# Start-up layer-norm and hi/lo split of the first node tiles in a hand-synchronised GNN kernel

A Trainium2 kernel in raw Bass, reviewed for correctness before it was run.

## The reference

~~~python
import numpy as np
import jax
import jax.numpy as jnp
def _softmax(x, axis=-1):
    return jax.nn.softmax(x, axis=axis)
def _gelu(x):
    return jax.nn.gelu(x, approximate=True)
def _silu(x):
    return jax.nn.silu(x)
def _sigmoid(x):
    return jax.nn.sigmoid(x)
def _layernorm(x, axis=-1, eps=1e-05):
    m = jnp.mean(x, axis=axis, keepdims=True)
    v = jnp.var(x, axis=axis, keepdims=True)
    return (x - m) / jnp.sqrt(v + eps)
def _scatter_add(tgt, idx, src, axis=0):
    return tgt.at[idx].add(src)
def _segment_sum(src, seg, n):
    return jax.ops.segment_sum(src, seg, n)
kernel_name = 'mk_adj_preln_d1_adj_r2_568cc6'
def setup_inputs(seed: int=0):
    np.random.seed(seed)
    _w = jnp.asarray
    def _rec_inputs():
        import jax
        import jax.numpy as jnp
        _gk = jax.random.key(seed)
        x = 7.22e-05 + 1 * jax.random.normal(jax.random.fold_in(_gk, 1), (4096, 256), jnp.float32)
        _a = jax.random.bernoulli(jax.random.fold_in(_gk, 2), 0.000488281, (4096, 4096))
        _a = jnp.logical_or(_a, jnp.eye(4096, dtype=bool))
        _af = _a.astype(jnp.float32)
        _af = _af * jax.random.uniform(jax.random.fold_in(_gk, 3), (4096, 4096), jnp.float32, 0.05, 1)
        adj = _af
        return (x, adj)
    x, adj = _rec_inputs()
    def _L0_gnn_setup():
        import jax, jax.numpy as jnp
        import numpy as np
        N = 8192
        F_IN = 256
        F_OUT = 256
        key = jax.random.key(seed)
        k = jax.random.split(key, 6)
        h = jax.random.normal(k[0], (N, F_IN), dtype=jnp.float32)
        adj = jax.random.uniform(k[1], (N, N), dtype=jnp.float32)
        W_neigh = jax.random.normal(k[2], (F_OUT, F_IN), dtype=jnp.float32) * (1.0 / np.sqrt(F_IN))
        b_neigh = jax.random.normal(k[3], (F_OUT,), dtype=jnp.float32) * 0.01
        W_self = jax.random.normal(k[4], (F_OUT, F_IN), dtype=jnp.float32) * (1.0 / np.sqrt(F_IN))
        b_self = jax.random.normal(k[5], (F_OUT,), dtype=jnp.float32) * 0.01
        return {'h': h, 'adj': adj, 'W_neigh': W_neigh, 'b_neigh': b_neigh, 'W_self': W_self, 'b_self': b_self}
    _L0_gnn_all = _L0_gnn_setup()
    _L0_gnn_in = {k: v for k, v in _L0_gnn_all.items() if k in ('W_neigh', 'b_neigh', 'W_self', 'b_self')}
    del _L0_gnn_all
    return {'x': x, 'adj': adj, 'L0_gnn_W_neigh': _L0_gnn_in['W_neigh'], 'L0_gnn_b_neigh': _L0_gnn_in['b_neigh'], 'L0_gnn_W_self': _L0_gnn_in['W_self'], 'L0_gnn_b_self': _L0_gnn_in['b_self']}
def reference(x, adj, L0_gnn_W_neigh, L0_gnn_b_neigh, L0_gnn_W_self, L0_gnn_b_self):
    import jax
    import jax.numpy as jnp
    def _L0_gnn_ref(h, adj, W_neigh, b_neigh, W_self, b_self):
        import jax, jax.numpy as jnp
        import numpy as np
        N = 8192
        F_IN = 256
        F_OUT = 256
        deg = jnp.sum(adj, axis=1, keepdims=True) + 1e-05
        adj_norm = adj / deg
        h_neigh = adj_norm @ h
        out = h_neigh @ W_neigh.T + b_neigh + h @ W_self.T + b_self
        return jax.nn.relu(out)
    h = jnp.maximum(_layernorm(x, axis=-1), 0.0)
    x = x + _L0_gnn_ref(h, adj, L0_gnn_W_neigh, L0_gnn_b_neigh, L0_gnn_W_self, L0_gnn_b_self)
    return x
_drawn_inputs = setup_inputs
def setup_inputs(seed=0):
    import zlib
    import numpy as np
    out = dict(_drawn_inputs(seed))
    spreads = {}
    factors = {'L0_gnn_b_neigh': 8.0, 'L0_gnn_b_self': 8.0}
    for name, (base, spread) in spreads.items():
        noise = np.random.default_rng([zlib.crc32(name.encode()), seed]).standard_normal(out[name].shape)
        drawn = base * np.exp(spread * noise) if base else spread * noise
        out[name] = jnp.asarray(drawn.astype(out[name].dtype))
    for name, factor in factors.items():
        out[name] = (out[name] * factor).astype(out[name].dtype)
    return out
~~~

## The kernel before

This version failed with a data race:

~~~text
RaceCondition: Single-core race (core 0)
READ(h_row) without proper synchronization with prior op WRITE(h_row) which is DVE instruction #18, but this READ is only synchronized with DVE instructions through #17.
Prior Instruction I-1492 : DVE TensorScalarPtr wait:S[rstd_step_done]>=2 out=[dt.float32@h_row_set+256:[[1024, 128], [1, 256]]] in=[dt.float32@x_sb_set+256:[[8192, 128], [1, 256]], dt.float32@mv_set+2:[[64, 128], [1, 1]], dt.float32@rstd_set+1:[[32, 128], [1, 1]]] op0=AluOpType.subtract reverse0=False op1=AluOpType.mult reverse1=False apply_transpose=False is_tensor_scalar_addr=False is_scalar_tensor_tensor=False is_tensor_tensor_scan=False negate_second_output=False  update:S[first_tiles_scaled]++1
Current Instruction I-1494 : DVE TensorScalarPtr wait:S[first_tiles_h_hi]>=2 out=[dt.float32r@h_lo_set+256:[[8192, 128], [1, 256]]] in=[dt.float32@h_row_set+256:[[1024, 128], [1, 256]], 0, dt.float32@h_hi_set+256:[[8192, 128], [1, 256]]] op0=AluOpType.max reverse0=False op1=AluOpType.subtract reverse1=False apply_transpose=False is_tensor_scalar_addr=False is_scalar_tensor_tensor=True is_tensor_tensor_scan=False negate_second_output=False  update:S[h_lo_ready]++1
~~~

~~~python
from contextlib import ExitStack
import concourse.bass as bass
from concourse import mybir
P = 128
ALU = mybir.AluOpType
ACT = mybir.ActivationFunctionType
AX = mybir.AxisListType
F32 = mybir.dt.float32
F32R = mybir.dt.float32r
LN_EPS = 1e-5
DEG_EPS = 1e-5
RAW = 6
RING = 4
UJ = 2
UI = 4
WARM = 34
def gnn_layer(nc, x, adj, wn, ws, bn, bs, out):
    _, T, F = x.shape
    Q, U, _, _, _ = adj.shape
    KC = F // P
    R = UI * P
    S = Q * U
    assert U * UJ == T and Q * UI == T and F == 2 * P and Q % 2 == 0 and Q == 8 and U == 16
    order = [(s % 2, s // 2) for s in range(2 * U - 4)] + [(q, u) for q in range(2) for u in range(U - 2, U)]
    order += [(s // U, s % U) for s in range(2 * U, S)]
    last_unit = [max(s for s in range(S) if order[s][0] == q) for q in range(Q)]
    PAIRS = T // 2
    by_dma = [(0, u) for u in (0, 1, 3, 5, 7, 9, 11)] + [(1, u) for u in (0, 1, 2, 4, 6, 8, 10)]
    dma_from = [5, 8, 11, 15, 18, 22, 25, 28, 30, 33, 35, 38, 40, 43]
    by_vector = [order[s] not in by_dma for s in range(S)]
    vector_added = [sum(by_vector[:s + 1]) for s in range(S)]
    first_added = [min(s for s in range(S) if order[s][0] == q and by_vector[s]) for q in range(Q)]
    turn_at = [32, 44, 58, 68, 78] + [16 * q + 8 for q in range(5, Q)]
    own_at = [36, 48, 61, 71, 81] + [16 * q + 11 for q in range(5, Q)]
    weigh_at = [38, 53, 63, 73, 83] + [16 * (q + 1) + 2 for q in range(5, Q)]
    degrees_at = [w + 1 for w in weigh_at[:-1]]
    product_at = [31, 42, 57] + [last_unit[q] + 3 for q in range(3, Q)]
    fold_at = [30, 33] + [last_unit[q] + 1 for q in range(2, Q - 1)]
    halves_at = [(32, 35), (50, 51)]
    flip_at = [37, 52] + [last_unit[q] + 2 for q in range(2, Q - 1)]
    runs_at = [38, 53] + [last_unit[q] + 3 for q in range(2, Q - 1)]
    norm_at = [0, 0, 1, 2] + [2 * p - 5 for p in range(4, PAIRS)]
    make_at = [0, 2, 3] + [2 * p - 2 for p in range(3, PAIRS - 1)] + [2 * PAIRS - 5]
    split_at = [0, 2, 3] + [2 * p - 1 for p in range(3, PAIRS - 1)] + [2 * PAIRS - 4]
    with ExitStack() as ctx:
        def sb(name, shape, dt=F32):
            return ctx.enter_context(nc.sbuf_tensor(name, shape, dt))
        def sem(name):
            return ctx.enter_context(nc.semaphore(name))
        x_sb = sb("x_sb", [P, T, F])
        h_hi = sb("h_hi", [P, T, F], F32R)
        h_lo = sb("h_lo", [P, T, F], F32R)
        adj_raw = sb("adj_raw", [P, RAW, UJ, R])
        adj_hi = sb("adj_hi", [P, RING, UJ, R], F32R)
        adj_lo = sb("adj_lo", [P, RING, UJ, R], F32R)
        h_row = sb("h_row", [P, 2, 2, F])
        w_hi = sb("w_hi", [P, KC, 2, F], F32R)
        w_lo = sb("w_lo", [P, KC, 2, F], F32R)
        p_hi = sb("p_hi", [P, KC, R], F32R)
        p_lo = sb("p_lo", [P, KC, R], F32R)
        ht_hi = sb("ht_hi", [P, KC, R], F32R)
        ht_lo = sb("ht_lo", [P, KC, R], F32R)
        own = sb("own", [P, UI, F])
        total = sb("total", [P, 2, UJ, R])
        total_dma = sb("total_dma", [P, 2, UJ, R])
        sums = sb("sums", [P, 2, R])
        fold = sb("fold", [P, P])
        in_quarter = sb("in_quarter", [P, UI, 4])
        part = sb("part", [P, R // 32])
        picked = sb("picked", [P, UI, 4])
        ident = sb("ident", [P, P])
        b_sum = sb("b_sum", [P, 1, F])
        stats = sb("stats", [P, T, 6])
        mv = sb("mv", [P, T, 2])
        rstd = sb("rstd", [P, T])
        shift = sb("shift", [P, T])
        consts = sb("consts", [P, 3, 2])
        deg = sb("deg", [P, 3, UI])
        w_raw = own[:, :, :].rearrange("p (k w) f -> p k w f", w=2)
        b_raw = sums[:, 0, :].rearrange("p (b f) -> p b f", b=2)
        banks = ctx.enter_context(nc.psum_tensor("banks", [P, 8, 512], F32))
        s_x = [sem(f"x_pair_loaded{n}") for n in range(PAIRS)]
        s_x1 = sem("x_second_tile_loaded")
        s_w = sem("w_loaded")
        s_b = sem("b_loaded")
        s_raw = [sem(f"adj_raw_loaded{r}") for r in range(RAW)]
        s_warm = sem("warm_zeroed")
        s_var = sem("first_tiles_variances")
        s_first = sem("first_tiles_offsets")
        s_y = sem("first_tiles_scaled")
        s_hhi0 = sem("first_tiles_h_hi")
        s_hlo0 = sem("first_tile_h_lo")
        s_hi0 = sem("first_half_unit_hi")
        s_lo0 = sem("first_half_unit_lo")
        s_zero = sem("ident_zeroed")
        s_ident = sem("ident_ready")
        s_fold = sem("fold_step_done")
        s_quarter = sem("in_quarter_ready")
        s_flipped = sem("sums_flipped")
        s_part = sem("part_sums_ready")
        s_consts = sem("consts_ready")
        s_whi = sem("w_hi_ready")
        s_wlo = sem("w_lo_ready")
        s_bsum = sem("b_sum_ready")
        s_stats = sem("stats_done")
        s_mv = sem("mv_done")
        s_rstd = sem("rstd_step_done")
        s_minus = sem("minus_means_ready")
        s_norm = sem("norm_ready")
        s_h = sem("h_pair_ready")
        s_hhi = sem("h_hi_ready")
        s_hlo = sem("h_lo_ready")
        s_hi = sem("adj_hi_ready")
        s_lo = sem("adj_lo_ready")
        s_add = sem("unit_added")
        s_dadd = [sem(f"unit_added_by_dma{q}") for q in range(2)]
        s_used = sem("adj_unit_used")
        s_half = sem("first_feature_half_complete")
        s_upper = sem("last_block_upper_rows_complete")
        s_phi = sem("p_hi_ready")
        s_plo = sem("p_lo_ready")
        s_again = sem("h_again_ready")
        s_turned = sem("h_turned")
        s_hthi = sem("ht_hi_ready")
        s_htlo = sem("ht_lo_ready")
        s_own = sem("own_product_done")
        s_owned = sem("own_product_taken")
        s_ownb = sem("own_with_bias")
        s_folded = sem("total_folded")
        s_both = sem("dma_half_joined")
        s_sums = sem("degree_sums_joined")
        s_summed = sem("degrees_summed")
        s_deg = sem("degree_step_done")
        s_rdeg = sem("rdeg_ready")
        s_weighed = sem("weighed")
        s_joined = sem("rows_joined")
        s_relu = sem("relu_ready")
        s_final = sem("rows_final")
        s_last = sem("last_rows_joined")
        s_tail = [sem(f"last_rows_final{b}") for b in range(UI)]
        s_out = sem("out_stored")
        MAIN = [[0, 1], [2, 3]]
        SMALL = [4, 5]
        TURNED = [6, 7]
        SUMMED = 7
        TAIL = [4, 5, 0, 1]
        block = ctx.enter_context(nc.Block())
        @block.sync
        def _(sp):
            def load_x(p):
                sp.dma_start(x_sb[:, 2 * p:2 * p + 2, :], x[:, 2 * p:2 * p + 2, :]).then_inc(s_x[p], 16)
            def load_unit(s):
                q, u = order[s]
                if s >= RAW:
                    old = s - RAW
                    sp.wait_ge(s_hi, old + 1)
                    sp.wait_ge(s_lo, old + 1)
                    if by_vector[old]:
                        sp.wait_ge(s_add, vector_added[old])
                sp.dma_start(adj_raw[:, s % RAW, :, :], adj[q, u, :, :, :]).then_inc(s_raw[s % RAW], 16)
            def store_rows(q):
                rows = slice(q * UI, (q + 1) * UI)
                sp.wait_ge(s_final, q + 1)
                sp.dma_start(out[:, rows, :], x_sb[:, rows, :]).then_inc(s_out, 16)
            sp.dma_start(x_sb[:, 0, :], x[:, 0, :]).then_inc(s_x[0], 16)
            for s in range(S):
                load_unit(s)
                if s in (2, 3, 4):
                    load_x(s)
                if s >= 7 and s % 2 == 1 and (s + 3) // 2 < PAIRS:
                    load_x((s + 3) // 2)
                if s == 9:
                    sp.dma_start(w_raw[:, :, 0, :], wn).then_inc(s_w, 16)
                if s == 11:
                    sp.dma_start(w_raw[:, :, 1, :], ws).then_inc(s_w, 16)
                if s == 13:
                    sp.dma_start(b_raw[:, 0, :], bn.broadcast_to([P, F])).then_inc(s_b, 16)
                    sp.dma_start(b_raw[:, 1, :], bs.broadcast_to([P, F])).then_inc(s_b, 16)
                for q in range(Q - 1):
                    if s == weigh_at[q] + 12:
                        store_rows(q)
            for b in (0, 1, 3):
                row = slice((Q - 1) * UI + b, (Q - 1) * UI + b + 1)
                sp.wait_ge(s_tail[b], 1)
                sp.dma_start(out[:, row, :], x_sb[:, row, :]).then_inc(s_out, 16)
            sp.wait_ge(s_out, 16 * (Q - 1 + UI))
        @block.gpsimd
        def _(pool):
            def norm(p):
                cols = slice(2 * p, 2 * p + 2)
                pool.wait_ge(s_mv, p + 2)
                nc.gpsimd.tensor_tensor(rstd[:, cols], mv[:, cols, 1], consts[:, 0, :], ALU.add).then_inc(s_rstd, 1)
                pool.wait_ge(s_rstd, 2 * p)
                nc.gpsimd.tensor_tensor(rstd[:, cols], rstd[:, cols], consts[:, 1, :], ALU.pow).then_inc(s_rstd, 1)
                nc.gpsimd.tensor_tensor(shift[:, cols], mv[:, cols, 0], consts[:, 2, :], ALU.mult).then_inc(s_minus, 1)
                pool.wait_ge(s_rstd, 2 * p + 1)
                pool.wait_ge(s_minus, p - 1)
                nc.gpsimd.tensor_tensor(shift[:, cols], shift[:, cols], rstd[:, cols], ALU.mult).then_inc(s_norm, 1)
            def add_unit(n):
                q, u = by_dma[n]
                prior = sum(by_dma[m][0] == q for m in range(n))
                pool.wait_ge(s_used, dma_from[n])
                if prior >= 1:
                    pool.wait_ge(s_dadd[q], 16 * prior)
                    pool.dma_start(total_dma[:, q, :, :], adj[q, u, :, :, :], accum_op=ALU.add).then_inc(s_dadd[q], 16)
                else:
                    pool.dma_start(total_dma[:, q, :, :], adj[q, u, :, :, :]).then_inc(s_dadd[q], 16)
            def make_fold():
                nc.gpsimd.memset(fold[:, :], 0.0).then_inc(s_fold, 1)
                for n, d in enumerate(range(-96, 128, 32)):
                    pool.wait_ge(s_fold, n + 1)
                    nc.gpsimd.affine_select(out=fold[:, :], in_=fold[:, :], compare_op=ALU.not_equal, fill=1.0,
                                            base=d, pattern=[[-1, P]], channel_multiplier=1).then_inc(s_fold, 1)
            def add_bias(q):
                pool.wait_ge(s_owned, q + 1)
                if q == 0:
                    pool.wait_ge(s_bsum, 1)
                nc.gpsimd.tensor_tensor(own[:, :, :], own[:, :, :], b_sum[:, :, :].broadcast_to([P, UI, F]), ALU.add) \
                  .then_inc(s_ownb, 1)
            def add_x(q):
                rows = slice(q * UI, (q + 1) * UI)
                pool.wait_ge(s_relu, q + 1)
                nc.gpsimd.tensor_tensor(x_sb[:, rows, :], x_sb[:, rows, :], own[:, :, :], ALU.add).then_inc(s_final, 1)
            nc.gpsimd.memset(ident[:, :], 0.0).then_inc(s_zero, 1)
            for n, value in enumerate((LN_EPS, -0.5, -1.0)):
                nc.gpsimd.memset(consts[:, n, :], value).then_inc(s_consts, 1)
            pool.wait_ge(s_consts, 3)
            for n, cols in enumerate((slice(0, 1), slice(1, 2), slice(2, 4))):
                pool.wait_ge(s_var, n + 1)
                nc.gpsimd.tensor_tensor(rstd[:, cols], rstd[:, cols], consts[:, 1, 0:cols.stop - cols.start], ALU.pow) \
                  .then_inc(s_rstd, 1)
            pool.wait_ge(s_zero, 1)
            nc.gpsimd.affine_select(out=ident[:, :], in_=ident[:, :], compare_op=ALU.not_equal, fill=1.0,
                                    base=0, pattern=[[-1, P]], channel_multiplier=1).then_inc(s_ident, 1)
            for s in range(S):
                for p in range(2, PAIRS):
                    if s == norm_at[p]:
                        norm(p)
                if s == 30:
                    make_fold()
                for n in range(len(by_dma)):
                    if s == dma_from[n] + 3:
                        add_unit(n)
                for q in range(Q):
                    if s == own_at[q] + 5 and q < Q - 1:
                        add_bias(q)
                    if s == weigh_at[q] + 7 and q < Q - 1:
                        add_x(q)
            add_bias(Q - 1)
        @block.scalar
        def _(act):
            def split_unit(s):
                act.wait_ge(s_raw[s % RAW], 16 * (s // RAW + 1))
                if s >= RING:
                    act.wait_ge(s_used, s - RING + 1)
                nc.scalar.activation(adj_hi[:, s % RING, :, :], adj_raw[:, s % RAW, :, :], ACT.Copy).then_inc(s_hi, 1)
            def normalise(t, slot):
                return nc.scalar.activation(slot, x_sb[:, t, :], ACT.Relu, bias=shift[:, t:t + 1], scale=rstd[:, t:t + 1])
            def make_h(p):
                if p == 1:
                    act.wait_ge(s_first, 3)
                else:
                    act.wait_ge(s_norm, p - 1)
                    act.wait_ge(s_hlo, p - 1)
                normalise(2 * p, h_row[:, p % 2, 0, :])
                normalise(2 * p + 1, h_row[:, p % 2, 1, :]).then_inc(s_h, 1)
            def first_split(a):
                act.wait_ge(s_first, a + 1)
                normalise(a, h_hi[:, a, :]).then_inc(s_hhi0, 1)
            def first_half_unit(a):
                act.wait_ge(s_raw[0], 16)
                nc.scalar.activation(adj_hi[:, 0, a, :], adj_raw[:, 0, a, :], ACT.Copy).then_inc(s_hi0 if a == 0 else s_hi, 1)
            def split_h(p):
                act.wait_ge(s_h, p)
                nc.scalar.activation(h_hi[:, 2 * p:2 * p + 2, :], h_row[:, p % 2, :, :], ACT.Copy).then_inc(s_hhi, 1)
            def make_h_again(q, t):
                if q == 0:
                    act.wait_ge(s_hlo, T // 2)
                else:
                    act.wait_ge(s_turned, 2 * q)
                normalise(q * UI + t, h_row[:, t // 2, 0, :])
                normalise(q * UI + t + 1, h_row[:, t // 2, 1, :]).then_inc(s_again, 1)
            def turned_high(q):
                if q >= 1:
                    act.wait_ge(s_own, 2 * q)
                for k in range(KC):
                    act.wait_ge(s_turned, 2 * q + k + 1)
                    nc.scalar.activation(ht_hi[:, k, :], banks[:, TURNED[k], :], ACT.Copy).then_inc(s_hthi, 1)
            def take_own(q):
                act.wait_ge(s_own, 2 * q + 2)
                if q >= 1:
                    act.wait_ge(s_final, q)
                nc.scalar.activation(own[:, 0:2, :], banks[:, SMALL[0], :].rearrange("p (t f) -> p t f", t=2), ACT.Copy)
                nc.scalar.activation(own[:, 2:4, :], banks[:, SMALL[1], :].rearrange("p (t f) -> p t f", t=2), ACT.Copy) \
                  .then_inc(s_owned, 1)
            def product_high(q):
                if q >= 1:
                    act.wait_ge(s_weighed, 2 * q)
                for k in range(KC):
                    if k == 0:
                        act.wait_ge(s_half, q + 1)
                    else:
                        act.wait_ge(s_used, last_unit[q] + 1)
                    nc.scalar.activation(p_hi[:, k, :], banks[:, MAIN[q % 2][k], :], ACT.Copy).then_inc(s_phi, 1)
            def relu(q):
                act.wait_ge(s_joined, q + 1)
                nc.scalar.activation(own[:, :, :], own[:, :, :], ACT.Relu).then_inc(s_relu, 1)
            def last_product(half):
                rows = slice(half * R // 2, (half + 1) * R // 2)
                for k in range(KC):
                    if half == 0:
                        act.wait_ge(s_upper, 1)
                    elif k == 0:
                        act.wait_ge(s_half, Q)
                    else:
                        act.wait_ge(s_used, S)
                    nc.scalar.activation(p_hi[:, k, rows], banks[:, MAIN[(Q - 1) % 2][k], rows], ACT.Copy).then_inc(s_phi, 1)
            act.wait_ge(s_warm, 1)
            nc.scalar.dma_start(x_sb[:, 1, :], x[:, 1, :]).then_inc(s_x1, 16)
            nc.scalar.dma_start(x_sb[:, 2:4, :], x[:, 2:4, :]).then_inc(s_x[1], 16)
            first_split(0)
            first_half_unit(0)
            first_half_unit(1)
            first_split(1)
            for s in range(1, S):
                split_unit(s)
                for p in range(1, PAIRS):
                    if s == make_at[p]:
                        make_h(p)
                    if s == split_at[p]:
                        split_h(p)
                if s == 28:
                    act.wait_ge(s_w, 32)
                    nc.scalar.activation(w_hi[:, :, :, :], w_raw[:, :, :, :], ACT.Copy).then_inc(s_whi, 1)
                for q in range(Q):
                    if s in (turn_at[q], turn_at[q] + 1):
                        make_h_again(q, 2 * (s - turn_at[q]))
                    if s == turn_at[q] + 4:
                        turned_high(q)
                    if s == own_at[q] + 4:
                        take_own(q)
                    if s == product_at[q]:
                        product_high(q)
                    if s == weigh_at[q] + 6:
                        relu(q)
            act.wait_ge(s_weighed, 2 * (Q - 1))
            last_product(0)
            last_product(1)
            act.wait_ge(s_tail[2], 1)
            row = slice((Q - 1) * UI + 2, (Q - 1) * UI + 3)
            nc.scalar.dma_start(out[:, row, :], x_sb[:, row, :]).then_inc(s_out, 16)
        @block.vector
        def _(dve):
            def statistics(tiles, need):
                for t in tiles:
                    last = nc.vector.bn_stats(stats[:, t, :], x_sb[:, t, :])
                last.then_inc(s_stats, 1)
                dve.wait_ge(s_stats, need)
                for t in tiles:
                    last = nc.vector.bn_aggr(mv[:, t, :], stats[:, t, :])
                last.then_inc(s_mv, 1)
            def pair_statistics(p):
                dve.wait_ge(s_x[p], 16)
                statistics((2 * p, 2 * p + 1), p + 2)
            def first_variances(cols, n):
                dve.wait_ge(s_mv, n)
                nc.vector.tensor_scalar(rstd[:, cols], mv[:, cols, 1], LN_EPS, None, ALU.add).then_inc(s_var, 1)
            def first_offsets(cols, n):
                dve.wait_ge(s_rstd, n)
                nc.vector.scalar_tensor_tensor(out=shift[:, cols], in0=mv[:, cols, 0], scalar=-1.0, in1=rstd[:, cols],
                                               op0=ALU.mult, op1=ALU.mult).then_inc(s_first, 1)
            def first_scaled(t):
                dve.wait_ge(s_rstd, t + 1)
                nc.vector.tensor_scalar(h_row[:, 0, t, :], x_sb[:, t, :], mv[:, t, 0:1], rstd[:, t:t + 1],
                                        ALU.subtract, ALU.mult).then_inc(s_y, 1)
            def first_low(t):
                dve.wait_ge(s_hhi0, t + 1)
                nc.vector.scalar_tensor_tensor(out=h_lo[:, t, :], in0=h_row[:, 0, t, :], scalar=0.0,
                                               in1=h_hi[:, t, :].bitcast(F32), op0=ALU.max, op1=ALU.subtract) \
                  .then_inc(s_hlo0 if t == 0 else s_hlo, 1)
            def first_half_unit(a):
                dve.wait_ge(*((s_hi0, 1) if a == 0 else (s_hi, 1)))
                nc.vector.tensor_tensor(adj_lo[:, 0, a, :], adj_raw[:, 0, a, :], adj_hi[:, 0, a, :].bitcast(F32),
                                        ALU.subtract).then_inc(s_lo0 if a == 0 else s_lo, 1)
            def split_h(p):
                dve.wait_ge(s_hhi, p)
                nc.vector.tensor_tensor(h_lo[:, 2 * p:2 * p + 2, :], h_row[:, p % 2, :, :],
                                        h_hi[:, 2 * p:2 * p + 2, :].bitcast(F32), ALU.subtract).then_inc(s_hlo, 1)
            def split_unit(s):
                r = s % RING
                dve.wait_ge(s_hi, s + 1)
                if s >= RING:
                    dve.wait_ge(s_used, s - RING + 1)
                nc.vector.tensor_tensor(adj_lo[:, r, :, :], adj_raw[:, s % RAW, :, :], adj_hi[:, r, :, :].bitcast(F32),
                                        ALU.subtract).then_inc(s_lo, 1)
            def add_unit(s):
                q, u = order[s]
                if s == first_added[q]:
                    if q >= 2:
                        dve.wait_ge(s_folded, q - 1)
                    nc.vector.tensor_copy(total[:, q % 2, :, :], adj_raw[:, s % RAW, :, :]).then_inc(s_add, 1)
                else:
                    dve.wait_ge(s_add, vector_added[s] - 1)
                    nc.vector.tensor_tensor(total[:, q % 2, :, :], total[:, q % 2, :, :], adj_raw[:, s % RAW, :, :],
                                            ALU.add).then_inc(s_add, 1)
            def fold_sums(q):
                dve.wait_ge(s_add, vector_added[last_unit[q]])
                nc.vector.tensor_tensor(sums[:, q % 2, :], total[:, q % 2, 0, :], total[:, q % 2, 1, :], ALU.add) \
                  .then_inc(s_folded, 1)
            def join_half(q, a):
                dve.wait_ge(s_dadd[q], 16 * sum(b == q for b, _ in by_dma))
                if a == 0:
                    dve.wait_ge(s_folded, q + 1)
                else:
                    dve.wait_ge(s_both, 2 * q + 1)
                nc.vector.tensor_tensor(sums[:, q % 2, :], sums[:, q % 2, :], total_dma[:, q, a, :], ALU.add) \
                  .then_inc(s_both, 1)
            def flip_sums(q):
                if q < 2:
                    dve.wait_ge(s_both, 2 * q + 2)
                else:
                    dve.wait_ge(s_folded, q + 1)
                nc.vector.transpose(total_dma[:, 0, 0, :], sums[:, q % 2, :]).then_inc(s_flipped, 1)
            def sum_runs(q):
                dve.wait_ge(s_flipped, q + 1)
                if q >= 1:
                    dve.wait_ge(s_summed, q)
                nc.vector.tensor_reduce(part[:, :], total_dma[:, 0, 0, :].rearrange("p (c s) -> p c s", s=32), AX.X, ALU.add) \
                  .then_inc(s_part, 1)
            def turned_low(q):
                for k in range(KC):
                    dve.wait_ge(s_hthi, 2 * q + k + 1)
                    nc.vector.tensor_tensor(ht_lo[:, k, :], banks[:, TURNED[k], :], ht_hi[:, k, :].bitcast(F32),
                                            ALU.subtract).then_inc(s_htlo, 1)
            def product_low(q):
                for k in range(KC):
                    dve.wait_ge(s_phi, 2 * q + k + 1)
                    nc.vector.tensor_tensor(p_lo[:, k, :], banks[:, MAIN[q % 2][k], :], p_hi[:, k, :].bitcast(F32),
                                            ALU.subtract).then_inc(s_plo, 1)
            def last_product_low(half):
                rows = slice(half * R // 2, (half + 1) * R // 2)
                for k in range(KC):
                    dve.wait_ge(s_phi, 2 * (Q - 1) + 2 * half + k + 1)
                    nc.vector.tensor_tensor(p_lo[:, k, rows], banks[:, MAIN[(Q - 1) % 2][k], rows],
                                            p_hi[:, k, rows].bitcast(F32), ALU.subtract).then_inc(s_plo, 1)
            def degrees(q):
                dve.wait_ge(s_summed, q + 1)
                if q == 0:
                    dve.wait_ge(s_quarter, 5)
                nc.vector.tensor_tensor(picked[:, :, :], banks[:, SUMMED, 0:R // 32].rearrange("p (t n) -> p t n", n=4),
                                        in_quarter[:, :, :], ALU.mult).then_inc(s_deg, 1)
                dve.wait_ge(s_deg, 3 * q + 1)
                nc.vector.tensor_reduce(deg[:, 2, :], picked[:, :, :], AX.X, ALU.add).then_inc(s_deg, 1)
                dve.wait_ge(s_deg, 3 * q + 2)
                nc.vector.tensor_scalar(deg[:, 0, :], deg[:, 2, :], DEG_EPS, None, ALU.add).then_inc(s_deg, 1)
                dve.wait_ge(s_deg, 3 * q + 3)
                nc.vector.reciprocal(deg[:, 1, :], deg[:, 0, :]).then_inc(s_rdeg, 1)
            def join_rows(q):
                dve.wait_ge(s_weighed, 2 * q + 2)
                dve.wait_ge(s_ownb, q + 1)
                dve.wait_ge(s_rdeg, q + 1)
                for t in range(UI):
                    last = nc.vector.scalar_tensor_tensor(
                        out=own[:, t, :], in0=banks[:, SMALL[t // 2], (t % 2) * F:(t % 2 + 1) * F],
                        scalar=deg[:, 1, t:t + 1], in1=own[:, t, :], op0=ALU.mult, op1=ALU.add)
                last.then_inc(s_joined, 1)
            nc.vector.memset(p_hi[:, 0, 0:P].bitcast(F32), 0.0).then_inc(s_warm, 1)
            nc.vector.memset(in_quarter[:, :, :], 0.0).then_inc(s_quarter, 1)
            dve.wait_ge(s_quarter, 1)
            for n in range(4):
                nc.vector.memset(in_quarter[32 * n:32 * n + 32, :, n], 1.0).then_inc(s_quarter, 1)
            dve.wait_ge(s_x[0], 16)
            statistics((0,), 1)
            first_variances(slice(0, 1), 1)
            first_offsets(slice(0, 1), 1)
            first_scaled(0)
            dve.wait_ge(s_x1, 16)
            statistics((1,), 2)
            first_variances(slice(1, 2), 2)
            first_low(0)
            first_half_unit(0)
            first_offsets(slice(1, 2), 2)
            first_scaled(1)
            first_low(1)
            first_half_unit(1)
            pair_statistics(1)
            first_variances(slice(2, 4), 3)
            split_unit(1)
            first_offsets(slice(2, 4), 3)
            pair_statistics(2)
            split_h(1)
            split_unit(2)
            pair_statistics(3)
            for s in range(3, S):
                if s < T and (s % 2 == 0 and s < T - 2 or s == T - 3):
                    split_h(order[s][1])
                split_unit(s)
                for p in range(4, PAIRS):
                    if s == norm_at[p]:
                        pair_statistics(p)
                if by_vector[s]:
                    add_unit(s)
                if s == 29:
                    dve.wait_ge(s_whi, 1)
                    nc.vector.tensor_tensor(w_lo[:, :, :, :], w_raw[:, :, :, :], w_hi[:, :, :, :].bitcast(F32),
                                            ALU.subtract).then_inc(s_wlo, 1)
                    dve.wait_ge(s_b, 32)
                    nc.vector.tensor_tensor(b_sum[:, 0, :], b_raw[:, 0, :], b_raw[:, 1, :], ALU.add).then_inc(s_bsum, 1)
                for q in range(Q):
                    if s == turn_at[q] + 4:
                        turned_low(q)
                    if s == product_at[q]:
                        product_low(q)
                for q in range(Q - 1):
                    if s == fold_at[q]:
                        fold_sums(q)
                    for a in range(2):
                        if q < 2 and s == halves_at[q][a]:
                            join_half(q, a)
                    if s == flip_at[q]:
                        flip_sums(q)
                    if s == runs_at[q]:
                        sum_runs(q)
                for q in range(Q):
                    if s == weigh_at[q] + 4:
                        degrees(q)
                    if s == weigh_at[q] + 5:
                        join_rows(q)
            fold_sums(Q - 1)
            flip_sums(Q - 1)
            sum_runs(Q - 1)
            last_product_low(0)
            degrees(Q - 1)
            last_product_low(1)
            dve.wait_ge(s_ownb, Q)
            dve.wait_ge(s_rdeg, Q)
            for t in range(UI):
                dve.wait_ge(s_weighed, 2 * (Q - 1) + t + 1)
                nc.vector.scalar_tensor_tensor(out=own[:, t, :], in0=banks[:, TAIL[t], 0:F], scalar=deg[:, 1, t:t + 1],
                                               in1=own[:, t, :], op0=ALU.mult, op1=ALU.add).then_inc(s_last, 1)
                row = (Q - 1) * UI + t
                dve.wait_ge(s_last, t + 1)
                nc.vector.scalar_tensor_tensor(out=x_sb[:, row, :], in0=own[:, t, :], scalar=0.0, in1=x_sb[:, row, :],
                                               op0=ALU.max, op1=ALU.add).then_inc(s_tail[t], 1)
        @block.tensor
        def _(pe):
            def first_unit():
                for a in range(UJ):
                    for stage, (m, part) in enumerate(((h_hi, adj_hi), (h_lo, adj_hi), (h_hi, adj_lo))):
                        if stage == 0:
                            pe.wait_ge(*((s_hi0, 1) if a == 0 else (s_hi, 1)))
                            pe.wait_ge(s_hhi0, a + 1)
                        elif stage == 1:
                            pe.wait_ge(*((s_hlo0, 1) if a == 0 else (s_hlo, 1)))
                        else:
                            pe.wait_ge(*((s_lo0, 1) if a == 0 else (s_lo, 1)))
                        for k in range(KC):
                            done = nc.tensor.matmul(banks[:, MAIN[0][k], :], m[:, a, k * P:(k + 1) * P], part[:, 0, a, :],
                                                    start=(a == 0 and stage == 0), stop=False)
                done.then_inc(s_used, 1)
            def add_unit(s):
                q, u = order[s]
                r = s % RING
                if u == 0 and q >= 2:
                    pe.wait_ge(s_plo, 2 * (q - 1))
                for stage, (m, part) in enumerate(((h_hi, adj_hi), (h_lo, adj_hi), (h_hi, adj_lo))):
                    if stage == 0:
                        pe.wait_ge(s_hi, s + 1)
                        if 2 <= s < T:
                            pe.wait_ge(s_hhi, u)
                    elif stage == 1:
                        if 2 <= s < T:
                            pe.wait_ge(s_hlo, u + 1)
                    else:
                        pe.wait_ge(s_lo, s + 1)
                    for k in range(KC):
                        for a in range(UJ):
                            j = UJ * u + a
                            done = nc.tensor.matmul(banks[:, MAIN[q % 2][k], :], m[:, j, k * P:(k + 1) * P], part[:, r, a, :],
                                                    start=(j == 0 and stage == 0), stop=False)
                done.then_inc(s_used, 1)
            def close_block(s):
                q, u = order[s]
                r = s % RING
                if s < T:
                    pe.wait_ge(s_hlo, u + 1)
                pe.wait_ge(s_lo, s + 1)
                for k in range(KC):
                    bank = banks[:, MAIN[q % 2][k], :]
                    feats = slice(k * P, (k + 1) * P)
                    for a in range(UJ):
                        j = UJ * u + a
                        nc.tensor.matmul(bank, h_hi[:, j, feats], adj_hi[:, r, a, :], start=False, stop=False)
                        nc.tensor.matmul(bank, h_lo[:, j, feats], adj_hi[:, r, a, :], start=False, stop=False)
                        done = nc.tensor.matmul(bank, h_hi[:, j, feats], adj_lo[:, r, a, :], start=False, stop=(a == UJ - 1))
                    if k == 0:
                        done.then_inc(s_half, 1)
                done.then_inc(s_used, 1)
            def close_half(half):
                rows = slice(half * R // 2, (half + 1) * R // 2)
                for k in range(KC):
                    bank = banks[:, MAIN[(Q - 1) % 2][k], rows]
                    feats = slice(k * P, (k + 1) * P)
                    for s in (S - 2, S - 1):
                        pe.wait_ge(s_lo, s + 1)
                        for a in range(UJ):
                            j = UJ * order[s][1] + a
                            last = s == S - 1 and a == UJ - 1
                            nc.tensor.matmul(bank, h_hi[:, j, feats], adj_hi[:, s % RING, a, rows], start=False, stop=False)
                            nc.tensor.matmul(bank, h_lo[:, j, feats], adj_hi[:, s % RING, a, rows], start=False, stop=False)
                            done = nc.tensor.matmul(bank, h_hi[:, j, feats], adj_lo[:, s % RING, a, rows], start=False, stop=last)
                    if half == 1 and k == 0:
                        done.then_inc(s_half, 1)
                if half == 0:
                    done.then_inc(s_upper, 1)
                else:
                    done.then_inc(s_used, 2)
            def turn(q):
                pe.wait_ge(s_again, 2 * q + 2)
                if q == 0:
                    pe.wait_ge(s_ident, 1)
                else:
                    pe.wait_ge(s_htlo, 2 * q)
                if q >= 1:
                    pe.wait_ge(s_deg, 3 * q)
                for k in range(KC):
                    for t in range(UI):
                        last = nc.tensor.transpose(banks[:, TURNED[k], t * P:(t + 1) * P],
                                                   h_row[:, t // 2, t % 2, k * P:(k + 1) * P], ident[:, :])
                    last.then_inc(s_turned, 1)
            def small_product(bank, high, low, which, t):
                cols = slice(t * P, (t + 1) * P)
                terms = [(m, w, k) for k in range(KC) for m, w in ((high, w_hi), (high, w_lo), (low, w_hi))]
                for n, (m, w, k) in enumerate(terms):
                    last = nc.tensor.matmul(bank, m[:, k, cols], w[:, k, which, :], start=(n == 0),
                                            stop=(n == len(terms) - 1))
                return last
            def own_product(q):
                pe.wait_ge(s_htlo, 2 * q + 2)
                if q == 0:
                    pe.wait_ge(s_wlo, 1)
                else:
                    pe.wait_ge(s_joined, q)
                for t in range(UI):
                    last = small_product(banks[:, SMALL[t // 2], (t % 2) * F:(t % 2 + 1) * F], ht_hi, ht_lo, 1, t)
                    if t % 2 == 1:
                        last.then_inc(s_own, 1)
            def sum_degrees(q):
                pe.wait_ge(s_part, q + 1)
                pe.wait_ge(s_htlo, 2 * q + 2)
                if q == 0:
                    pe.wait_ge(s_fold, 8)
                else:
                    pe.wait_ge(s_deg, 3 * q)
                nc.tensor.matmul(banks[:, SUMMED, 0:R // 32], fold[:, :], part[:, :], start=True, stop=True) \
                  .then_inc(s_summed, 1)
            def weigh(q):
                pe.wait_ge(s_plo, 2 * q + 2)
                pe.wait_ge(s_owned, q + 1)
                for t in range(UI):
                    last = small_product(banks[:, SMALL[t // 2], (t % 2) * F:(t % 2 + 1) * F], p_hi, p_lo, 0, t)
                    if t % 2 == 1:
                        last.then_inc(s_weighed, 1)
            def weigh_last():
                pe.wait_ge(s_owned, Q)
                for t in range(UI):
                    pe.wait_ge(s_plo, 2 * Q + 2 * (t // 2))
                    small_product(banks[:, TAIL[t], 0:F], p_hi, p_lo, 0, t).then_inc(s_weighed, 1)
            pe.wait_ge(s_warm, 1)
            for _ in range(WARM):
                nc.tensor.matmul(banks[:, SMALL[0], 0:P], p_hi[:, 0, 0:P], p_hi[:, 0, 0:P], start=True, stop=True)
            first_unit()
            for s in range(1, S - 2):
                if s in last_unit:
                    close_block(s)
                else:
                    add_unit(s)
                for q in range(Q):
                    if s == turn_at[q]:
                        turn(q)
                    if s == own_at[q]:
                        own_product(q)
                    if s == weigh_at[q]:
                        weigh(q)
                    if q < Q - 1 and s == degrees_at[q]:
                        sum_degrees(q)
            close_half(0)
            sum_degrees(Q - 1)
            close_half(1)
            weigh_last()
def kernel(x, adj, L0_gnn_W_neigh, L0_gnn_b_neigh, L0_gnn_W_self, L0_gnn_b_self):
    import numpy as np
    import concourse.bacc as bacc
    from concourse.bass_utils import run_bass_kernel_spmd
    x, adj, wn, bn, ws, bs = (np.asarray(a) for a in (
        x, adj, L0_gnn_W_neigh, L0_gnn_b_neigh, L0_gnn_W_self, L0_gnn_b_self))
    N, F = x.shape
    T, Q, U = N // P, N // (UI * P), N // (UJ * P)
    def turned_weights(w):
        return w.T.reshape(F // P, P, F).transpose(1, 0, 2)
    arrays = {
        "x_in": x.reshape(T, P, F).transpose(1, 0, 2),
        "adj_in": adj.reshape(Q, UI * P, U, UJ, P).transpose(0, 2, 4, 3, 1),
        "w_neigh": turned_weights(wn),
        "w_self": turned_weights(ws),
        "b_neigh": bn.reshape(1, F),
        "b_self": bs.reshape(1, F),
    }
    arrays = {name: np.ascontiguousarray(a) for name, a in arrays.items()}
    nc = bacc.Bacc("TRN2", target_bir_lowering=False, num_devices=1)
    args = [nc.dram_tensor(name, a.shape, mybir.dt.from_np(a.dtype), kind="ExternalInput").ap()
            for name, a in arrays.items()]
    args.append(nc.dram_tensor("rows_out", (P, T, F), F32, kind="ExternalOutput").ap())
    gnn_layer(nc, *args)
    result = run_bass_kernel_spmd(nc, [arrays], core_ids=[0])
    rows = result.results[0]["rows_out"]
    return np.ascontiguousarray(rows.transpose(1, 0, 2)).reshape(N, F)
~~~

## The change

The kernel computes x plus the ReLU of a GNN layer on layer-normed features. Each fp32 operand of the aggregation and weight products is split into a rounded float32r high part and a low remainder, so that three fast matmuls approach fp32 accuracy. To start the tensor engine early, the first two tiles take a short path: ScalarE writes `h_hi` directly, while VectorE scales the same rows into `h_row` and subtracts to get `h_lo`. The change makes the low-part step wait for VectorE's own scaled rows through `s_y`, which supplies the order the race report asked for.

~~~diff
--- before.py
+++ after.py
@@ -374,8 +374,9 @@
                 nc.vector.tensor_scalar(h_row[:, 0, t, :], x_sb[:, t, :], mv[:, t, 0:1], rstd[:, t:t + 1],
                                         ALU.subtract, ALU.mult).then_inc(s_y, 1)
             def first_low(t):
                 dve.wait_ge(s_hhi0, t + 1)
+                dve.wait_ge(s_y, t + 1)
                 nc.vector.scalar_tensor_tensor(out=h_lo[:, t, :], in0=h_row[:, 0, t, :], scalar=0.0,
                                                in1=h_hi[:, t, :].bitcast(F32), op0=ALU.max, op1=ALU.subtract) \
                   .then_inc(s_hlo0 if t == 0 else s_hlo, 1)
             def first_half_unit(a):
~~~

## The check

The check is the build for the chip, then a run in the instruction-level simulator with its race detector on. The run must end, and the outputs must be finite and agree with the reference within bounds. The ways it can end:

A. it passes
B. a data race: two accesses to the same memory (SBUF, PSUM or DRAM) that nothing orders, a PSUM bank conflict among them
C. a semaphore race: a wait that different increments can meet, or an increment or clear that is not ordered with a wait and can change what the wait sees
D. deadlock or hang: instructions wait on each other for ever, whether the build finds the cycle, the simulator stops, or the run times out
E. NaN or inf turns up in an output or on the way
F. wrong values: finite, but they differ from the reference by more than the check allows
G. a read of memory that was never written or still holds another tile's data, or an access out of bounds
H. the build refuses the kernel: no space, an operand or instruction that the hardware rules do not allow, or a check of the builder such as low-precision accumulation
I. the chip stops the program with an error

## The review, before the run

**The changed place.** `first_scaled(t)` writes `h_row[:, 0, t, :]` and raises `s_y` to t+1. `first_low(t)` now waits `s_y >= t + 1` as well as `s_hhi0`. The Trainium skill's VectorE page says the pipeline drain does not make a same-engine read-after-write safe, so the wait is needed. Both increments are issued earlier in the same VectorE stream, so the wait cannot block. This closes the reported race.

**Start-up counts.**
- `s_rstd` reaches 3 from Pool's three early steps. `norm(p)` then takes it to 2p and 2p+1, matching its waits.
- `s_hlo` is 1 after `first_low(1)` and p+1 after `split_h(p)`. `make_h(2)` reuses `h_row[0]` after `s_hlo >= 1`, which covers both early tiles. Later `make_h(p)` calls wait for p-1, the reader two pairs back.
- `s_hi` and `s_lo` are s+1 after unit s. The ring waits on `s_used` (s-RING+1) cover PE and, through the PE's `s_lo` wait, VectorE.
- `load_unit` waits for `s_hi`, `s_lo` and, where VectorE adds the unit, `s_add`. Units 0 to 3 are all in `by_dma`, so starting VectorE's loop at 3 skips no add.

**PSUM.** Bank 7 is shared by `TURNED[1]` and `SUMMED`. `sum_degrees` waits `s_htlo` and `turn` waits `s_deg >= 3q`. MAIN banks are reopened after `s_plo`. SMALL banks are handed over through `s_owned` and `s_joined`. These are safe.

**Aliases.** `w_raw` lies in `own`; `take_own(0)` follows `s_own`, which follows `s_wlo`. `b_raw` lies in `sums[:, 0]`. `fold_sums(0)` at s=30 overwrites it after the `b_sum` read at s=29. Its `s_add` wait reaches only `add_unit(29)`, which precedes that read. This is a write after a read on one in-order engine, so it is probably accepted, but it is a small race risk.

**Degree schedule: the place that deserves the least trust.** With U=16, `last_unit[2]` is 47. The lists for q = 0, 1, 2, 3 are then:
- `fold_at`: 30, 33, 48, 64
- `flip_at`: 37, 52, 49, 65
- `runs_at`: 38, 53, 50, 66

Block 1's joins are at s=50 and 51, so its flip comes at 52. Block 2's flip is already at 49. VectorE therefore issues the flips in the order 0, 2, 1.

The waits assume block order: `sum_runs(q)` does `dve.wait_ge(s_flipped, q + 1)`.
- After `flip_sums(0)` at 37, `s_flipped` is 1.
- After `flip_sums(2)` at 49, it is 2. Its own wait, `s_folded >= 3`, is met at s=48.
- At s=50 `sum_runs(2)` waits for `s_flipped >= 3`.

The only remaining source of that third increment is `flip_sums(1)` at s=52, later in the same in-order VectorE stream. No other engine raises `s_flipped`, so VectorE waits for itself.

The next wait in `sum_runs(2)` is unreachable too. It needs `s_summed >= 2`, which is PE's `sum_degrees(1)` at PE step 54. That step needs `s_part >= 2`, which would come from the same blocked reduction or a later one.

The rest then stops. `split_unit(51)` on VectorE never runs, `s_lo` stays at 51, and PE blocks in unit 51. `s_used` freezes, ScalarE blocks on its ring, and SP blocks in `load_unit`. The final `s_out` wait is never met.

**Does anything stop the run earlier?** Block 0's path was followed up to s=49: turn at 32, own product at 36, weigh at 38, degrees at 42, join at 43, ReLU at 44 and `add_x` at 45. Every wait has an earlier supplier. The DMA accumulates for q=0 and q=1 are serialised by `s_dadd[q]`, and the last needs only `s_used >= 43`. SBUF comes to about 207.5 KiB, and the earlier version with the same tensors built and reached simulation. Numerics and the final stores are never reached.

Chances: A 2%, B 11%, C 1%, D 82%, E 1%, F 1%, G 1%, H 1%, I 0%.

Forecast: D.

## The result

The version failed with a data race.

~~~text
RaceCondition: Single-core race (core 0)
WRITE(sums) without proper synchronization with prior op READ(sums) which is DVE instruction #144, but this WRITE is only synchronized with DVE instructions through #142.
Prior Instruction I-1740 : DVE TensorTensor wait:S[b_loaded]>=32 out=[dt.float32@b_sum_set:[[256, 128], [1, 256]]] in=[dt.float32@sums_set:[[1024, 128], [1, 256]], dt.float32@sums_set+256:[[1024, 128], [1, 256]]] op=AluOpType.add  update:S[b_sum_ready]++1
Current Instruction I-1747 : DVE TensorTensor wait:S[unit_added]>=16 out=[dt.float32@sums_set:[[1024, 128], [1, 512]]] in=[dt.float32@total_set:[[2048, 128], [1, 512]], dt.float32@total_set+512:[[2048, 128], [1, 512]]] op=AluOpType.add  update:S[total_folded]++1
~~~

## The repair

A later version passed the same check. Against the failing version:

~~~diff
--- before.py
+++ after.py
@@ -37,8 +37,8 @@
     product_at = [31, 42, 57] + [last_unit[q] + 3 for q in range(3, Q)]
     fold_at = [30, 33] + [last_unit[q] + 1 for q in range(2, Q - 1)]
     halves_at = [(32, 35), (50, 51)]
-    flip_at = [37, 52] + [last_unit[q] + 2 for q in range(2, Q - 1)]
-    runs_at = [38, 53] + [last_unit[q] + 3 for q in range(2, Q - 1)]
+    flip_at = [37, 52, 55] + [last_unit[q] + 2 for q in range(3, Q - 1)]
+    runs_at = [38, 53, 56] + [last_unit[q] + 3 for q in range(3, Q - 1)]
     norm_at = [0, 0, 1, 2] + [2 * p - 5 for p in range(4, PAIRS)]
     make_at = [0, 2, 3] + [2 * p - 2 for p in range(3, PAIRS - 1)] + [2 * PAIRS - 5]
     split_at = [0, 2, 3] + [2 * p - 1 for p in range(3, PAIRS - 1)] + [2 * PAIRS - 4]
@@ -116,7 +116,6 @@
         s_dadd = [sem(f"unit_added_by_dma{q}") for q in range(2)]
         s_used = sem("adj_unit_used")
         s_half = sem("first_feature_half_complete")
-        s_upper = sem("last_block_upper_rows_complete")
         s_phi = sem("p_hi_ready")
         s_plo = sem("p_lo_ready")
         s_again = sem("h_again_ready")
@@ -179,7 +178,7 @@
                 for q in range(Q - 1):
                     if s == weigh_at[q] + 12:
                         store_rows(q)
-            for b in (0, 1, 3):
+            for b in (3, 0, 1):
                 row = slice((Q - 1) * UI + b, (Q - 1) * UI + b + 1)
                 sp.wait_ge(s_tail[b], 1)
                 sp.dma_start(out[:, row, :], x_sb[:, row, :]).then_inc(s_out, 16)
@@ -247,6 +246,10 @@
                     if s == weigh_at[q] + 7 and q < Q - 1:
                         add_x(q)
             add_bias(Q - 1)
+            for t in range(2):
+                row = (Q - 1) * UI + t
+                pool.wait_ge(s_relu, Q + t)
+                nc.gpsimd.tensor_tensor(x_sb[:, row, :], x_sb[:, row, :], own[:, t, :], ALU.add).then_inc(s_tail[t], 1)
         @block.scalar
         def _(act):
             def split_unit(s):
@@ -305,16 +308,6 @@
             def relu(q):
                 act.wait_ge(s_joined, q + 1)
                 nc.scalar.activation(own[:, :, :], own[:, :, :], ACT.Relu).then_inc(s_relu, 1)
-            def last_product(half):
-                rows = slice(half * R // 2, (half + 1) * R // 2)
-                for k in range(KC):
-                    if half == 0:
-                        act.wait_ge(s_upper, 1)
-                    elif k == 0:
-                        act.wait_ge(s_half, Q)
-                    else:
-                        act.wait_ge(s_used, S)
-                    nc.scalar.activation(p_hi[:, k, rows], banks[:, MAIN[(Q - 1) % 2][k], rows], ACT.Copy).then_inc(s_phi, 1)
             act.wait_ge(s_warm, 1)
             nc.scalar.dma_start(x_sb[:, 1, :], x[:, 1, :]).then_inc(s_x1, 16)
             nc.scalar.dma_start(x_sb[:, 2:4, :], x[:, 2:4, :]).then_inc(s_x[1], 16)
@@ -343,9 +336,10 @@
                         product_high(q)
                     if s == weigh_at[q] + 6:
                         relu(q)
-            act.wait_ge(s_weighed, 2 * (Q - 1))
-            last_product(0)
-            last_product(1)
+            product_high(Q - 1)
+            for t in range(2):
+                act.wait_ge(s_last, t + 1)
+                nc.scalar.activation(own[:, t, :], own[:, t, :], ACT.Relu).then_inc(s_relu, 1)
             act.wait_ge(s_tail[2], 1)
             row = slice((Q - 1) * UI + 2, (Q - 1) * UI + 3)
             nc.scalar.dma_start(out[:, row, :], x_sb[:, row, :]).then_inc(s_out, 16)
@@ -406,6 +400,10 @@
                                             ALU.add).then_inc(s_add, 1)
             def fold_sums(q):
                 dve.wait_ge(s_add, vector_added[last_unit[q]])
+                if q == 0:
+                    dve.wait_ge(s_bsum, 1)
+                if q >= 2:
+                    dve.wait_ge(s_flipped, q - 1)
                 nc.vector.tensor_tensor(sums[:, q % 2, :], total[:, q % 2, 0, :], total[:, q % 2, 1, :], ALU.add) \
                   .then_inc(s_folded, 1)
             def join_half(q, a):
@@ -421,6 +419,8 @@
                     dve.wait_ge(s_both, 2 * q + 2)
                 else:
                     dve.wait_ge(s_folded, q + 1)
+                if q >= 1:
+                    dve.wait_ge(s_part, q)
                 nc.vector.transpose(total_dma[:, 0, 0, :], sums[:, q % 2, :]).then_inc(s_flipped, 1)
             def sum_runs(q):
                 dve.wait_ge(s_flipped, q + 1)
@@ -438,12 +438,6 @@
                     dve.wait_ge(s_phi, 2 * q + k + 1)
                     nc.vector.tensor_tensor(p_lo[:, k, :], banks[:, MAIN[q % 2][k], :], p_hi[:, k, :].bitcast(F32),
                                             ALU.subtract).then_inc(s_plo, 1)
-            def last_product_low(half):
-                rows = slice(half * R // 2, (half + 1) * R // 2)
-                for k in range(KC):
-                    dve.wait_ge(s_phi, 2 * (Q - 1) + 2 * half + k + 1)
-                    nc.vector.tensor_tensor(p_lo[:, k, rows], banks[:, MAIN[(Q - 1) % 2][k], rows],
-                                            p_hi[:, k, rows].bitcast(F32), ALU.subtract).then_inc(s_plo, 1)
             def degrees(q):
                 dve.wait_ge(s_summed, q + 1)
                 if q == 0:
@@ -530,15 +524,15 @@
             fold_sums(Q - 1)
             flip_sums(Q - 1)
             sum_runs(Q - 1)
-            last_product_low(0)
             degrees(Q - 1)
-            last_product_low(1)
+            product_low(Q - 1)
             dve.wait_ge(s_ownb, Q)
             dve.wait_ge(s_rdeg, Q)
             for t in range(UI):
                 dve.wait_ge(s_weighed, 2 * (Q - 1) + t + 1)
                 nc.vector.scalar_tensor_tensor(out=own[:, t, :], in0=banks[:, TAIL[t], 0:F], scalar=deg[:, 1, t:t + 1],
                                                in1=own[:, t, :], op0=ALU.mult, op1=ALU.add).then_inc(s_last, 1)
+            for t in range(2, UI):
                 row = (Q - 1) * UI + t
                 dve.wait_ge(s_last, t + 1)
                 nc.vector.scalar_tensor_tensor(out=x_sb[:, row, :], in0=own[:, t, :], scalar=0.0, in1=x_sb[:, row, :],
@@ -597,23 +591,19 @@
                     if k == 0:
                         done.then_inc(s_half, 1)
                 done.then_inc(s_used, 1)
-            def close_half(half):
-                rows = slice(half * R // 2, (half + 1) * R // 2)
-                for k in range(KC):
-                    bank = banks[:, MAIN[(Q - 1) % 2][k], rows]
-                    feats = slice(k * P, (k + 1) * P)
-                    for s in (S - 2, S - 1):
-                        pe.wait_ge(s_lo, s + 1)
-                        for a in range(UJ):
-                            j = UJ * order[s][1] + a
-                            last = s == S - 1 and a == UJ - 1
-                            nc.tensor.matmul(bank, h_hi[:, j, feats], adj_hi[:, s % RING, a, rows], start=False, stop=False)
-                            nc.tensor.matmul(bank, h_lo[:, j, feats], adj_hi[:, s % RING, a, rows], start=False, stop=False)
-                            done = nc.tensor.matmul(bank, h_hi[:, j, feats], adj_lo[:, s % RING, a, rows], start=False, stop=last)
-                    if half == 1 and k == 0:
-                        done.then_inc(s_half, 1)
-                if half == 0:
-                    done.then_inc(s_upper, 1)
+            def close_last(k):
+                bank = banks[:, MAIN[(Q - 1) % 2][k], :]
+                feats = slice(k * P, (k + 1) * P)
+                for s in (S - 2, S - 1):
+                    pe.wait_ge(s_lo, s + 1)
+                    for a in range(UJ):
+                        j = UJ * order[s][1] + a
+                        last = s == S - 1 and a == UJ - 1
+                        nc.tensor.matmul(bank, h_hi[:, j, feats], adj_hi[:, s % RING, a, :], start=False, stop=False)
+                        nc.tensor.matmul(bank, h_lo[:, j, feats], adj_hi[:, s % RING, a, :], start=False, stop=False)
+                        done = nc.tensor.matmul(bank, h_hi[:, j, feats], adj_lo[:, s % RING, a, :], start=False, stop=last)
+                if k == 0:
+                    done.then_inc(s_half, 1)
                 else:
                     done.then_inc(s_used, 2)
             def turn(q):
@@ -664,9 +654,15 @@
                         last.then_inc(s_weighed, 1)
             def weigh_last():
                 pe.wait_ge(s_owned, Q)
-                for t in range(UI):
-                    pe.wait_ge(s_plo, 2 * Q + 2 * (t // 2))
-                    small_product(banks[:, TAIL[t], 0:F], p_hi, p_lo, 0, t).then_inc(s_weighed, 1)
+                for k in range(KC):
+                    pe.wait_ge(s_plo, 2 * (Q - 1) + k + 1)
+                    for t in range(UI):
+                        cols = slice(t * P, (t + 1) * P)
+                        for n, (m, w) in enumerate(((p_hi, w_hi), (p_hi, w_lo), (p_lo, w_hi))):
+                            last = nc.tensor.matmul(banks[:, TAIL[t], 0:F], m[:, k, cols], w[:, k, 0, :],
+                                                    start=(k == 0 and n == 0), stop=(k == KC - 1 and n == 2))
+                        if k == KC - 1:
+                            last.then_inc(s_weighed, 1)
             pe.wait_ge(s_warm, 1)
             for _ in range(WARM):
                 nc.tensor.matmul(banks[:, SMALL[0], 0:P], p_hi[:, 0, 0:P], p_hi[:, 0, 0:P], start=True, stop=True)
@@ -685,9 +681,9 @@
                         weigh(q)
                     if q < Q - 1 and s == degrees_at[q]:
                         sum_degrees(q)
-            close_half(0)
+            close_last(0)
             sum_degrees(Q - 1)
-            close_half(1)
+            close_last(1)
             weigh_last()
 def kernel(x, adj, L0_gnn_W_neigh, L0_gnn_b_neigh, L0_gnn_W_self, L0_gnn_b_self):
     import numpy as np
~~~

## Which parts matter

Each of these was run through the same check:

- the repair without its part at lines 424 to 446 (from `nc.vector.transpose(total_dma[:, 0, 0, :], sums[:, q % 2, :]).then_inc`) of the failing version: passed the check
- only the part of the repair at lines 308 to 409 (from `def last_product(half):`) of the failing version: deadlocked ("DeadlockException: Deadlock detected! / simulate(): machine quiescent with 53 timeline(s) still parked — deadlock: /   core 0 I-1105: parked on SemWait { wait: SyncWait { sync_type: semaphore, id: 156, ant_name: Some("adj_unit_used"), wait_mode: sem_ge_imm, wait_value: Some(52), wait_reg: None }, receive_overhead_ns: 8 }")
- the repair without its part at lines 40 to 119 (from `flip_at = [37, 52] + [last_unit[q] + 2 for q in range(2, Q - 1)]`) of the failing version: deadlocked ("DeadlockException: Deadlock detected! / simulate(): machine quiescent with 54 timeline(s) still parked — deadlock: /   core 0 I-1106: parked on SemWait { wait: SyncWait { sync_type: semaphore, id: 156, ant_name: Some("adj_unit_used"), wait_mode: sem_ge_imm, wait_value: Some(51), wait_reg: None }, receive_overhead_ns: 8 }")
- the repair without its part at lines 182 to 250 (from `for b in (0, 1, 3):`) of the failing version: deadlocked ("DeadlockException: Deadlock detected! / simulate(): machine quiescent with 5 timeline(s) still parked — deadlock: /   core 0 I-4938: parked on SemWait { wait: SyncWait { sync_type: semaphore, id: 97, ant_name: Some("barrier_Pool_Activation_PE_DVE_SP_release"), wait_mode: sem_ge_imm, wait_value: Some(1), wait_reg: None }, receive_overhead_ns: 4 }")
- only the part of the repair at lines 182 to 250 (from `for b in (0, 1, 3):`) of the failing version: failed with a data race, as before
- only the part of the repair at lines 533 to 542 (from `last_product_low(0)`) of the failing version: failed with a data race, as before

## Why

**The fault.** The bias rows are staged inside `sums`: `b_raw = sums[:, 0, :].rearrange("p (b f) -> p b f", b=2)`. VectorE reads them at s = 29 in the `b_sum` addition, which raises `s_bsum`. At s = 30 (`fold_at[0]`), `fold_sums(0)` writes the same bytes, `sums[:, 0, :]`. Its only wait is `dve.wait_ge(s_add, vector_added[last_unit[q]])`.

**The arithmetic.** `last_unit[0]` is 29. Of units 0 to 29, fourteen are in `by_dma`, so `vector_added[29]` is 16, the `S[unit_added]>=16` of the message. That count is met when `add_unit(29)` completes.

At s = 29 VectorE's code runs `add_unit(29)`, then the `w_lo` subtraction, then the `b_sum` addition. The `b_sum` read is #144, so `add_unit(29)` is #142: "only synchronized with DVE instructions through #142". At s = 30, `split_unit(30)` and `add_unit(30)` come before the fold. The first waits on other engines' counts and the second on `s_add >= 16` again, so neither covers #144.

The edited line did its work: the earlier race on `h_row` is gone and the run reaches this one.

**What removes it.** The cure is `if q == 0: dve.wait_ge(s_bsum, 1)` in `fold_sums`. It waits for the reading instruction's own increment, so it is a true order and does not merely quiet the check. The part at lines 308 to 409, which contains it, ended the race when applied alone. The parts at 182 to 250 and 533 to 542, applied alone, left the race as before.

**A second fault behind it.** With the race gone, that run deadlocked, because `flip_at` and `runs_at` put block 2 ahead of block 1.
- `flip_sums(0)` runs at 37 and `flip_sums(2)` at 49, so `s_flipped` is 2.
- At s = 50, `sum_runs(2)` waits for 3. The third increment is `flip_sums(1)` at s = 52, later in the same VectorE stream.
- `s_lo` stops at 51 and PE stops in unit 51 with `s_used` at 51.
- ScalarE's `split_unit(55)` needs 55 − 4 + 1 = 52, the parked value.

The repair without lines 40 to 119 also deadlocked, at 51. There the added `dve.wait_ge(s_part, q)` stops `flip_sums(2)` one step earlier, at s = 49. Moving block 2 to 55 and 56 restores the order 0, 1, 2.

**What has nothing to do with the race.** The `s_part` wait in `flip_sums` is not needed to pass this check: the repair without lines 424 to 446 passed. The new tail (`close_last`, the `weigh_last` loop, Pool adding two of the last rows, the store order) serves the end of the run. The deadlock when lines 182 to 250 are left out arises within that rewrite: VectorE no longer raises `s_tail[0]` and `s_tail[1]`, and Pool does not yet.

**Not settled.** The `s_bsum` wait together with the new `flip_at` and `runs_at` is a smaller candidate, not run as a pair. The old tail was never reached. There ScalarE reads one half of a MAIN bank's columns while `close_half(1)` may write the other half, and no wait separates them. No run shows whether that would fail. The `s_flipped` wait in `fold_sums` was not isolated either.

## On a chip

Harm from this race is unlikely: `fold_sums(0)` follows the read on the same in-order engine with two VectorE operations between. The Trainium skill's VectorE page found one intervening operation enough against stale same-engine reads, but it measured read-after-write and not this write-after-read. The deadlock behind it would hang a chip, since by the code VectorE waits on its own later instruction.

## The review in hindsight

The review named the pair that failed and chose another letter. It had the alias, the trip numbers and the reach of the wait right: "Its `s_add` wait reaches only `add_unit(29)`, which precedes that read."

The next step went wrong: "This is a write after a read on one in-order engine, so it is probably accepted, but it is a small race risk." It took it as likely that the detector passes a same-engine write after a read.

Two things argued against that before this run. The earlier report was itself between two VectorE instructions and counted which DVE numbers were synchronised. The kernel also guards this very kind of pair elsewhere: `add_unit` runs `dve.wait_ge(s_folded, q - 1)` before VectorE overwrites a `total` slot that VectorE's own `fold_sums` read.

The section asking what could stop the run earlier checked that block 0's waits are supplied and that the DMA accumulates are serialised, but did not come back to this pair. The race at s = 30 comes well before s = 49.

The deadlock was traced correctly, down to `s_lo` at 51 and PE in unit 51. The run of lines 308 to 409 alone confirms it, but as the second fault.

## What to carry to other kernels

When a small wait cures one race, look for the next pair of the same kind: this detector also demanded a semaphore order for a write after a read between two VectorE instructions. For a buffer borrowed as staging space through an alias, find the first real write and check that its wait reaches the last staging read, not merely an instruction just before it. When two faults are found, order them by when the run meets them before choosing one. Where a wait counts blocks by index, check that the schedule lists issue the blocks in that order.
